# A change to a kernel

A Trainium2 kernel in raw Bass for eight cores. Each change is traced through the code before it is run; then its result is given, and at the end why.

## The inputs

From the reference program:

~~~python
kernel_name = 'mk_xattn_ffn_d2_seqx_r8_b441b2'
~~~

The reference program's inputs, by name, type and shape, before any split over the cores:

~~~text
x: float32 [16, 64, 512]
ctx_4096: float32 [16, 64, 512]
pos_BxS2: int32 [16, 64]
mask_BxSxS2_ik0: int32 [16, 64, 64]
L0_xattn_Wq: float32 [512, 4096]
L0_xattn_Wk: float32 [512, 1024]
L0_xattn_Wv: float32 [512, 1024]
L0_xattn_Wo: float32 [4096, 512]
L0_ffn_w_gate: float32 [256, 512]
L0_ffn_s_wgate: float32 [256]
L0_ffn_w_up: float32 [256, 512]
L0_ffn_s_wup: float32 [256]
L0_ffn_w_down: float32 [512, 256]
L0_ffn_s_wdown: float32 [512]
L0_ffn_inv_gate: float32 [512]
L0_ffn_inv_up: float32 [512]
L0_ffn_inv_inter: float32 [256]
L1_xattn_Wq: float32 [1536, 512]
L1_xattn_Wk: float32 [384, 512]
L1_xattn_Wv: float32 [384, 512]
L1_xattn_Wo: float32 [512, 1536]
L1_ffn_gate: float32 [8, 16]
L1_ffn_kernel: float32 [512, 512]
L1_ffn_bias: float32 [512]
L1_ffn_lora_A: float32 [16, 32, 512]
L1_ffn_lora_B: float32 [16, 512, 32]
L1_ffn_lora_A_shared: float32 [32, 512]
L1_ffn_lora_B_shared: float32 [512, 32]
~~~

## The kernel

This version passes the check below. Parts that the changes do not touch are left out, as marked.

~~~python
from contextlib import ExitStack
import concourse.bass as bass
from concourse import mybir
P = 128
F32 = mybir.dt.float32
F32R = mybir.dt.float32r
BF16 = mybir.dt.bfloat16
I32 = mybir.dt.int32
U32 = mybir.dt.uint32
ALU = mybir.AluOpType
ACT = mybir.ActivationFunctionType
AX = mybir.AxisListType.X
CORES = 8
B, S, E = 16, 64, 512
NB = B // CORES
KE = E // P
# ... lines 17 to 22 left out
NLORA, RANK = 16, 32
HIDDEN = -1e18
LEFT, RIGHT = slice(0, E // 2), slice(E // 2, E)
D0, G0 = 128, 8
D1, G1 = 96, 4
HPG = 4
# ... lines 29 to 33 left out
GROUPS = G0 + G1
RAW_SLOTS, RING_SLOTS = 9, 3
UNITS_SPLIT = (0, 1, 2, 3, 4, 5, 6)
SECOND_SPLIT = ["KX", "r0", "VX", "r1", "r2", "r3"]
CHUNKS = [("K0", P, KE, E)]
OUT_LAG = 4
SIDE = ["V0", None, "K1", "V1"] + [f"o{_g}" for _g in range(G0)]
for _g in range(G0):
    _beside = [(SIDE[_g], P, KE, E)] if SIDE[_g] else []
    _query = [(f"q{_g}", P, KE, HPG * D0)]
    CHUNKS += _query + _beside if _g else _beside + _query
CHUNKS += [("o4", P, KE, E)]
CHUNKS += [("DN", P, INTER // P, E), ("o5", P, KE, E), ("o6", P, KE, E), ("GU", P, KE, 2 * INTER), ("o7", P, KE, E)]
CHUNKS += [("KX", P, KE, G1 * D1), ("VX", P, KE, G1 * D1)]
CHUNKS += [(f"r{_g}", P, KE, HPG * D1) for _g in range(G1)] + [("A", P, KE, E), ("B", P, KE, E)]
CHUNKS += [(f"p{_g}", P, THIRDS, E) for _g in range(G1)] + [("KN", P, KE, E)]
NAMES = [c[0] for c in CHUNKS]
# ... lines 51 to 57 stand in the diff
USED = [f"o{_u}" for _u in UNITS_SPLIT] + SECOND_SPLIT
# ... lines 59 to 65 stand in the diff
ROW_PARTS = [("inv_gate", E), ("inv_up", E), ("inv_inter", INTER), ("s_gate_up", 2 * INTER), ("s_down", E), ("bias", E)]
def row_at(part):
    at = 0
    for name, n in ROW_PARTS:
        if name == part:
            return at, n
        at += n
def need(eng, sem, value):
    if value > 0:
        eng.wait_ge(sem, value)
def build(nc, x, ctxT, pos, mask, table, rows, gcol, eye32, las, lbs, w, out):
    with ExitStack() as ctx:
# ... lines 78 to 81 left out
        def bank(name, n=1):
            return ctx.enter_context(nc.psum_tensor(name, [P, n, 512], F32))
        raw = sb("raw", [P, RAW_SLOTS, 2048])
        ring_h = sb("ring_h", [P, RING_SLOTS, 2048], F32R)
        ring_l = sb("ring_l", [P, RING_SLOTS, 2048], F32R)
        kept = sb("kept", [P, 2, KE * G1 * D1])
        ctx_f = sb("ctx_f", [P, KE, P])
        x_f = sb("x_f", [P, KE, P])
        xres = sb("xres", [P, E])
        xn = sb("xn", [P, E])
# ... lines 92 to 95 left out
        ident = sb("ident", [P, P])
# ... lines 97 to 107 left out
        q_int = sb("q_int", [P, 2, KE, P], F32R)
        ae = sb("ae", [P, KE, 2 * RANK])
        be = sb("be", [P, E])
        ax = sb("ax", [P, P])
        gates = sb("gates", [P, NLORA * RANK // P])
        eyes = sb("eyes", [P, RANK])
# ... lines 114 to 117 left out
        rstd = sb("rstd", [P, 1])
# ... lines 119 to 130 left out
        ps_t = bank("ps_t")[:, 0, :]
        ps_s = bank("ps_s")[:, 0, :]
        ps_p = bank("ps_p")[:, 0, :]
        ps_a = bank("ps_a", 2)
        ps_y = bank("ps_y")[:, 0, :]
        raw_loaded = [[sem(f"raw_loaded{i}_{h}") for h in range(2)] for i in range(RAW_SLOTS)]
        k0_loaded = [sem(f"k0_loaded{k}") for k in range(KE)]
        kept_loaded = [[sem(f"kept_loaded{i}_{h}") for h in range(2)] for i in range(len(KEPT))]
        s = {n: sem(n) for n in [
            "ctx_loaded", "x_loaded", "pos_loaded", "mask_loaded", "rope_loaded", "lora_loaded", "stored",
            "raw_used", "down_used", "w_scaled", "w_hi", "w_lo",
# ... lines 142 to 149 stand in the diff
        r_loaded = {n: sem(f"{n}_loaded") for n, _ in ROW_PARTS}
        taken = [s["proj_taken0"], s["proj_taken1"]]
        gate_xs, up_xs = sm[:, 0, :], sm[:, 1, :]
        xb = xn[:, 0:E // 2].bitcast(BF16)
# ... lines 154 to 160 stand in the diff
        k0T = kT[:, :].rearrange("p (g n) -> p g n", g=G0)
        k1T = kT[:, :].rearrange("p (g c n) -> p g c n", g=G1, c=2)
        def v1(t):
            return t[:, 0:NB * G1 * D1].rearrange("p (b n) -> p b n", b=NB)
        def raw_view(name):
            rows_, blocks, cols = SHAPE[name]
            at = kept[:, KEPT.index(name), :] if name in KEPT else raw[:, RAWS.index(name) % RAW_SLOTS, :]
            return at[0:rows_, 0:blocks * cols].rearrange("p (k n) -> p k n", k=blocks)
        def parts(name):
            rows_, blocks, cols = SHAPE[name]
            both = (t[0:rows_, SPLIT.index(name) % RING_SLOTS, 0:blocks * cols] for t in (ring_h, ring_l))
            return tuple(t.rearrange("p (k n) -> p k n", k=blocks) for t in both)
        def used(name):
            if name == "GU":
                return f["up_mm"], 1
            if name == "DN":
                return f["down"], 2
            if name in USED:
                return s["ring_used"], USED.index(name) + 1
            return s["raw_used"], WHOLE.index(name) + 1
# ... lines 181 to 183 left out
        def halves_done(name, h):
            return 2 * SPLIT.index(name) + h + 1
        def split_done(eng, name):
            eng.wait_ge(s["w_lo"], halves_done(name, 1))
        def proj(name, cols=512):
            return ps_proj[:, PROJ.index(name) % 2, 0:cols]
        def proj_free(eng, name):
            n = PROJ.index(name)
            need(eng, taken[n % 2], n // 2)
        def proj_ready(name):
            if name in ("KX", "VX"):
                return s["proj_ready"], ("KX", "VX").index(name) + 1
            return used({"KL": "KX", "VL": "VX"}.get(name, name))
        def proj_out(name):
            n = PROJ.index(name)
# ... lines 199 to 201 left out
        def staged_free(eng, name):
            n = STAGED.index(name)
            if n >= 2:
                last = STAGED[n - 2]
                if last in ROTATED:
                    eng.wait_ge(s["rotated"], ROTATED.index(last) + 1)
                else:
                    eng.wait_ge(s["turn_ready"], TURNS.index(last) + 1)
        def scores_bank(u):
            return proj(f"r{G1 - 2}") if u == GROUPS - 1 else ps_s
        def x_halves():
            return [t[:, 0:E // 2].rearrange("p (k n) -> p k n", k=KE // 2) for t in (ps_t, ps_a[:, 1, :])]
# ... lines 214 to 221 stand in the diff
        def load_weight(sp, name):
            for h in range(2):
                if name in KEPT:
                    sp.dma_start(half(raw_view(name), h), half(w[name], h)).then_inc(kept_loaded[KEPT.index(name)][h], 16)
                    continue
                n = RAWS.index(name)
                if n >= RAW_SLOTS and h == 0:
                    last = RAWS[n - RAW_SLOTS]
                    if last in WHOLE:
                        sp.wait_ge(s["raw_used"], WHOLE.index(last) + 1)
                    elif last in FOLDED:
                        sp.wait_ge(s["fold_mm"], FOLDED.index(last) + 1)
                    else:
                        split_done(sp, last)
                sp.dma_start(half(raw_view(name), h), half(w[name], h)).then_inc(raw_loaded[n % RAW_SLOTS][h], 16)
        def loaded(name, h):
            if name in KEPT:
                return kept_loaded[KEPT.index(name)][h], 16
            n = RAWS.index(name)
            return raw_loaded[n % RAW_SLOTS][h], 16 * (n // RAW_SLOTS + (n % RAW_SLOTS != 0))
        @block.sync
        def _(sp):
            sp.dma_start(pos_raw[:, :], pos).then_inc(s["pos_loaded"], 16)
            sp.dma_start(ctx_f[:, :, :], ctxT).then_inc(s["ctx_loaded"], 16)
            for k in range(KE):
                sp.dma_start(raw_view("K0")[:, k, :], w["K0"][:, k, :]).then_inc(k0_loaded[k], 16)
            sp.dma_start(xres[:, :], x).then_inc(s["x_loaded"], 16)
            for h in range(2):
                sp.dma_start(mask_raw[64 * h:64 * h + 64, :], mask).then_inc(s["mask_loaded"], 16)
            for name in NAMES[1:]:
                load_weight(sp, name)
                for part in {"q7": ["s_down"], "VX": ["inv_gate", "inv_up", "inv_inter", "s_gate_up"], "p3": ["bias"]}.get(name, []):
                    at, n = row_at(part)
                    sp.dma_start(row[part][:, :], rows[at:at + n].partition_broadcast(P)).then_inc(r_loaded[part], 16)
                if name == "B":
                    for dst, src in [(gates[:, :], gcol), (eyes[:, :], eye32), (be[RANK:2 * RANK, :], lbs),
                                     (ae[:, :, RANK:2 * RANK], las.rearrange("p (k n) -> p k n", k=KE))]:
                        sp.dma_start(dst, src).then_inc(s["lora_loaded"], 16)
            for n, (_, cc) in enumerate(out_parts()):
                sp.wait_ge(s["out_ready"], n + 1)
                sp.dma_start(out[:, cc], xres[:, cc]).then_inc(s["stored"], 16)
            sp.wait_ge(s["stored"], 16 * OUT_PARTS)
        def pe_whole(pe, job, name, src, which=(0, 1)):
            w_ = raw_view(name)
            n = SHAPE[name][2]
            for h in which:
                if h == 0:
                    proj_free(pe, job)
                pe.wait_ge(*loaded(name, h))
                for k in (2 * h, 2 * h + 1):
                    last = pe.matmul(proj(job, n), src[:, k, :], w_[:, k, :], start=k == 0, stop=k == KE - 1)
            if 1 in which:
                last.then_inc(s["raw_used"] if job in WHOLE else s["proj_ready"], 1)
        def pe_split(pe, job, name, which=(0, 1)):
            wh, wl = parts(name)
            n = SHAPE[name][2]
            for h in which:
                if h == 0:
                    proj_free(pe, job)
# ... lines 281 to 292 stand in the diff
            w_ = raw_view(name)
            for h in which:
                if h == 0:
                    proj_free(pe, name)
                if name != "K0":
                    pe.wait_ge(*loaded(name, h))
                for k in (2 * h, 2 * h + 1):
                    if name == "K0":
                        pe.wait_ge(k0_loaded[k], 16)
                    for i in range(HPG):
                        last = pe.matmul(proj(name)[:, i * P:i * P + P], w_[:, k, i * P:i * P + P], src[:, k, :],
# ... lines 304 to 306 left out
        def pe_turn(pe, name, pieces):
            n = TURNS.index(name)
            need(pe, s["turn_taken"], n)
            pe.wait_ge(s["ident_ready"], 1)
            for i, src in enumerate(pieces):
                last = pe.transpose(ps_t[0:src.shape[1], i * P:i * P + P], src, ident[:, :])
# ... lines 313 to 316 left out
        def pe_turn_x(pe, name, n):
            if name != "x0":
                need(pe, s["turn_taken"], TURNS.index(name))
            pe.wait_ge(s["ident_ready"], 1)
            for h, ps in enumerate(x_halves()):
                if name == "x2" and h:
                    pe.wait_ge(s["x_centred"], 1)
                else:
                    pe.wait_ge(s["x_normed"], {"x0": 1, "x2": 3, "x3": 4}[name] + h)
                for i in range(KE // 2):
                    k = KE // 2 * h + i
                    last = pe.transpose(ps[:, i, :], xn[:, k * P:k * P + P], ident[:, :])
                last.then_inc(s["x0_turned"] if name == "x0" else s["turn_ready"] if h else s["x_half"], 1)
        def x_copied(eng, n, h):
            if n == 1:
                eng.wait_ge(s["x_copied_act"], h + 1)
            else:
                eng.wait_ge(*((s["x_copied_act"], n + 1) if h else (s["x_copied"], n - 1)))
        def pe_scores(pe, u):
# ... lines 336 to 343 left out
            else:
                pe.wait_ge(s["turn_taken"], TURNS.index(f"r{u - G0}") + 1)
                pe.wait_ge(*(proj_out(f"r{G1 - 2}") if u == GROUPS - 1 else (s["exps"], 4 * u)))
# ... lines 347 to 358 left out
        def pe_attend(pe, u):
# ... lines 360 to 373 left out
            last.then_inc(s["attn"], 1)
        def out_weights(u):
            return f"o{u}" if u < G0 else f"p{u - G0}"
        def pe_output(pe, u, blocks=range(HPG)):
            name = out_weights(u)
            n = SHAPE[name][1]
            pe.wait_ge(s["at_taken"], u + 1)
            need(pe, s["at_taken_dve"], u - G0 + 1)
            if name in SPLIT:
                wh, wl = parts(name)
                for k in blocks:
                    pe.wait_ge(s["w_lo"], halves_done(name, k // 2))
                    pe.matmul(ps_y, at_h[:, u % 3, k, :], wh[:, k, :], start=False, stop=False)
                    pe.matmul(ps_y, at_h[:, u % 3, k, :], wl[:, k, :], start=False, stop=False)
                pe.wait_ge(s["at_lo"], u + 1)
                for k in blocks:
                    last = pe.matmul(ps_y, at_l[:, u % 3, k, :], wh[:, k, :], start=False, stop=u == G0 - 1 and k == n - 1)
                if n - 1 in blocks:
                    last.then_inc(s["ring_used"], 1)
                return
            for k in blocks:
                if k >= n:
                    continue
                if k % 2 == 0:
                    pe.wait_ge(*loaded(name, k // 2))
                last = pe.matmul(ps_y, at[:, u % 2, k, :], raw_view(name)[:, k, :], start=False, stop=u in (G0 - 1, GROUPS - 1) and k == n - 1)
# ... lines 400 to 408 left out
        def pe_fold(pe, name):
            n = FOLDED.index(name)
            if n == 0:
                pe.wait_ge(s["lora_loaded"], 64)
                pe.wait_ge(s["turn_taken"], TURNS.index("r3") + 1)
            need(pe, s["fold_taken"], n)
            pe.wait_ge(s["folded"], n + 1)
            if n:
                last = pe.matmul(ps_t[0:RANK, :], eyes[:, :], raw_view(name)[:, 0, :], start=True, stop=True)
            else:
# ... lines 419 to 424 stand in the diff
                if m == 0 and k % (KE // 2) == 0:
                    pe.wait_ge(f["qT_gate_ok"], k // (KE // 2) + 1)
                pe.matmul(ps_a[:, m, 0:INTER], q_int[:, m, k, :], high[:, k, cc], start=k == 0, stop=False)
                last = pe.matmul(ps_a[:, m, 0:INTER], q_int[:, m, k, :], low[:, k, cc], start=False, stop=k == KE - 1)
            return last
        def pe_warm(pe, n, ps=ps_p):
            for _ in range(n):
                pe.matmul(ps[:, 0:P], ident[:, :], ident[:, :], start=True, stop=True)
        def pe_warm_after(pe, ps, *steps):
# ... lines 434 to 436 left out
        def pe_residual(pe):
            pe.matmul(ps_y, ident[:, :], xres[:, :], start=True, stop=False)
        @block.tensor
        def _(pe):
# ... lines 441 to 446 left out
            for i in range(2):
                last = pe.transpose(ps_s[:, i * P:i * P + P], rope[:, i * D0:i * D0 + D0], ident[:, :])
# ... lines 449 to 453 left out
            x_copied(pe, 1, 1)
            pe_heads(pe, "q0", x_f)
            pe_heads(pe, "q1", x_f)
            pe_scores(pe, 0)
            for i in range(2, G0):
                pe_heads(pe, f"q{i}", x_f, (0,))
                if i > 2:
                    pe_scores(pe, i - 1)
                pe_heads(pe, f"q{i}", x_f, (1,))
# ... lines 463 to 493 left out
            pe.wait_ge(s["turn_taken"], TURNS.index("KX") + 1)
# ... lines 495 to 514 left out
            pe.wait_ge(s["turn_taken"], TURNS.index("inter") + 1)
            for n, (dst, cc) in enumerate(out_parts(ps_p)):
                for k in range(INTER // P):
                    pe.matmul(dst, iqT_int[:, k, :], dn_h[:, k, cc], start=k == 0, stop=False)
                    last = pe.matmul(dst, iqT_int[:, k, :], dn_l[:, k, cc], start=False, stop=k == INTER // P - 1)
                last.then_inc(f["down"], 1)
            pe_warm(pe, 4, ps_a[:, 0, :])
            pe.wait_ge(s["x_added"], 2)
            pe_residual(pe)
            pe_turn_x(pe, "x2", 2)
            pe_split(pe, "KL", "KX")
            pe_split(pe, "r0", "r0")
            pe_turn_staged(pe, "KL", D1)
            pe_split(pe, "VL", "VX", (0,))
            pe_turn_staged(pe, "r0", D1)
            pe_split(pe, "VL", "VX", (1,))
            pe_scores(pe, G0)
            pe_split(pe, "r1", "r1")
            pe_split(pe, "r2", "r2", (0,))
            pe_turn_staged(pe, "r1", D1)
            pe_split(pe, "r2", "r2", (1,))
            pe_scores(pe, G0 + 1)
            pe_probsT(pe, G0)
            pe_turn_staged(pe, "r2", D1)
            pe_split(pe, "r3", "r3", (0,))
            pe_attend(pe, G0)
            pe_split(pe, "r3", "r3", (1,))
            pe_scores(pe, G0 + 2)
            pe_turn_staged(pe, "r3", D1)
# ... lines 544 to 553 left out
            pe_output(pe, G0 + 1, (2,))
            pe_probsT(pe, G0 + 3)
            pe_output(pe, G0 + 2, (0, 1))
            pe_attend(pe, G0 + 3)
            pe_output(pe, G0 + 2, (2,))
            pe_fold(pe, "B")
            pe_output(pe, G0 + 3)
            pe_warm(pe, WARM_LAST)
            pe.wait_ge(s["fold_taken"], 2)
# ... lines 563 to 593 stand in the diff
            else:
                act.wait_ge(*loaded(name, h))
            n = SPLIT.index(name)
            if n >= RING_SLOTS:
                act.wait_ge(*used(SPLIT[n - RING_SLOTS]))
            act.activation(half(parts(name)[0], h), half(raw_view(name), h), ACT.Copy).then_inc(s["w_hi"], 1)
        def act_x_copy(act):
            for h, ps in enumerate(x_halves()):
                act.wait_ge(s["x0_turned"], h + 1)
# ... lines 603 to 610 stand in the diff
        def act_v0(act, i):
            act.wait_ge(*proj_ready(f"V{i}"))
            act.activation(v[:, 512 * i:512 * i + 512], proj(f"V{i}"), ACT.Copy).then_inc(taken[PROJ.index(f"V{i}") % 2], 1)
        def act_qT(act, u):
            name, dim = f"r{u - G0}", D1
            act.wait_ge(s["turn_ready"], TURNS.index(name) + 1)
            need(act, s["scores"], u - 1)
            act.activation(qT[0:dim, u % 2, :].rearrange("p (b h q) -> p h b q", b=NB, h=HPG),
                           ps_t[0:dim, :].rearrange("p (h b q) -> p h b q", b=NB, h=HPG), ACT.Copy).then_inc(s["turn_taken"], 1)
        def act_exp(act, u, which=range(4)):
# ... lines 621 to 625 left out
            for i in which:
                dst = sm[:, u % 2, i * n:i * n + n]
                act.activation(dst, dst if u < G0 else scores_bank(u)[:, i * n:i * n + n], ACT.Exp, bias=negmax[:, u % 2, i:i + 1],
                               accum_out=sums[:, u % 2, i:i + 1]).then_inc(s["exps"], 1)
        def act_pT(act, u):
            n = 256 if u < G0 else 512
            act.wait_ge(s["probsT"], u + 1)
            need(act, s["attn"], u)
            act.activation(pT[:, 0:n], ps_p[:, 0:n], ACT.Copy).then_inc(s["pT_taken"], 1)
        def attn_ends(u, b):
            if u < G0:
                dst = at_h[:, u % 3, :, :] if u in UNITS_SPLIT else at[:, u % 2, :, :]
                return [(dst.rearrange("p h (b q) -> p b h q", b=NB),
                         ps_a[:, :, 0:256].rearrange("p b (h q) -> p b h q", h=HPG))]
            dst = at[:, u % 2, :, S * b:S * b + S]
            src = ps_a[:, b, 0:256].rearrange("p (h q) -> p h q", h=HPG)
            n = P - D1
            return [(dst[0:D1, 0:THIRDS, :], src[0:D1, 0:THIRDS, :])] + \
                   [(dst[D1:P, i, :], src[n * i:n * i + n, THIRDS, :]) for i in range(THIRDS)]
        def attn_free(eng, u):
            if u in UNITS_SPLIT and u >= 3:
                eng.wait_ge(*used(out_weights(u - 3)))
            elif u >= G0 + 1:
                eng.wait_ge(*used(out_weights(u - 2)))
        def act_attn(act, u):
            act.wait_ge(s["attn"], u + 1)
            attn_free(act, u)
            for dst, src in attn_ends(u, 0):
                last = act.activation(dst, src, ACT.Copy)
            last.then_inc(s["at_taken"], 1)
        def act_k1T(act, name, src):
            act.wait_ge(s["turn_ready"], TURNS.index(name) + 1)
            act.wait_ge(s["scores"], G0)
            act.activation(k1T[0:D1, :, src, :], ps_t[0:D1, :].rearrange("p (g n) -> p g n", g=G1), ACT.Copy)\
               .then_inc(s["turn_taken"], 1)
# ... lines 661 to 663 left out
        def act_v1(act, job, src):
            act.wait_ge(*proj_ready(job))
            act.wait_ge(s["attn"], G0)
            if job == "VL":
                act.wait_ge(s["ln_rstd"], 3)
            for dst, ps, scale in v1_ends(job, src, v):
                last = act.activation(dst, ps, ACT.Copy, scale=scale if job == "VL" else 1.0)
            last.then_inc(taken[PROJ.index(job) % 2], 1)
        def act_keys(act, name):
            act.wait_ge(*proj_ready(name))
            staged_free(act, name)
            if name == "KL":
                act.wait_ge(s["ln_rstd"], 3)
            act.activation(staged_at(name)[:, 0:G1 * D1], proj(name, G1 * D1), ACT.Copy, scale=rstd[:, :] if name == "KL" else 1.0)\
               .then_inc(taken[PROJ.index(name) % 2], 1)
        @block.scalar
        def _(act):
            act.wait_ge(s["rope_turned"], 1)
            act.activation(ropeT[:, :, :], ps_s[:, 0:2 * P].rearrange("p (c n) -> p c n", c=2), ACT.Copy).then_inc(s["rope_ready"], 1)
# ... lines 683 to 705 left out
            for name in ("GU", "DN", "KX"):
# ... lines 707 to 710 left out
            act.wait_ge(s["ln_rstd"], 2)
            act.activation(xb[:, RIGHT], centred[:, RIGHT], ACT.Copy, scale=rstd[:, :]).then_inc(f["xb_act"], 1)
            act_keys(act, "KX")
            act_k1T(act, "KX", 0)
            act.activation(xres[:, :], ps_y, ACT.Copy).then_inc(f["residual"], 1)
            act.wait_ge(f["rscale"], 1)
            act.activation(up_xs, up_xs, ACT.Copy, scale=rscale[:, 1:2], bias=ROUND).then_inc(f["q_up"], 1)
            for h, ps in enumerate(gate_halves()):
                act.wait_ge(f["qT_gate"], h + 1)
                act.activation(q_int[:, 0, KE // 2 * h:KE // 2 * h + KE // 2, :], ps, ACT.Copy, bias=-ROUND).then_inc(f["qT_gate_ok"], 1)
# ... lines 721 to 723 left out
            for h in range(2):
                act_hi(act, "r0", h)
            act.wait_ge(s["turn_ready"], TURNS.index("inter") + 1)
            act.activation(iqT_int, ps_t[:, 0:INTER].rearrange("p (k n) -> p k n", k=INTER // P), ACT.Copy, bias=-ROUND)\
               .then_inc(s["turn_taken"], 1)
            act_v1(act, "VX", 0)
            for h in range(2):
                act_hi(act, "VX", h)
            act_centre(act)
            act_x(act, "x2")
            act_keys(act, "KL")
            act_hi(act, "r1", 0)
            act_hi(act, "r1", 1)
            act_k1T(act, "KL", 1)
            act_hi(act, "r2", 0)
            act_qT(act, G0)
            act_hi(act, "r2", 1)
            act_v1(act, "VL", 1)
            act_hi(act, "r3", 0)
            act_hi(act, "r3", 1)
            act_exp(act, G0)
            act_qT(act, G0 + 1)
            act_pT(act, G0)
# ... lines 747 to 768 stand in the diff
        def half_lo(eng, name, h):
            eng.wait_ge(s["w_hi"], halves_done(name, h))
            ph, pl = parts(name)
            return sub_lo(eng, half(pl, h), half(raw_view(name), h), half(ph, h))
        def dve_lo(dve, name, *which):
            for h in which:
                half_lo(dve, name, h).then_inc(s["w_lo"], 1)
        def dve_norm(dve, n, beside=()):
            src = ps_y if n in (2, 4) else xres
            if n == 3:
                dve.wait_ge(s["ln_stats"], 4)
                dve.bn_aggr(mv[:, :], stats[:, :, :]).then_inc(s["ln_aggr"], 1)
            else:
                dve.bn_stats(stats[:, 0, :], src[:, :]).then_inc(s["ln_stats"], 1)
                dve.wait_ge(s["ln_stats"], {1: 1, 2: 2, 4: 5}[n])
                dve.bn_aggr(mv[:, :], stats[:, 0, :]).then_inc(s["ln_aggr"], 1)
            dve.wait_ge(s["ln_aggr"], n)
            for cc in {3: (LEFT,), 4: (LEFT, RIGHT)}.get(n, ()):
                dve.tensor_scalar(xn[:, cc], src[:, cc], mv[:, 0:1], None, ALU.subtract).then_inc(s["x_normed"], 1)
            dve.tensor_scalar(veps[:, :], mv[:, 1:2], EPS, None, ALU.add).then_inc(s["ln_veps"], 1)
            for work in beside:
                work()
            if n >= 3:
                return
            if n == 2:
                dve.tensor_scalar(centred, src[:, :], mv[:, 0:1], None, ALU.subtract).then_inc(f["centred"], 1)
                dve.wait_ge(f["centred"], 1)
                dve.wait_ge(s["ln_rstd"], 2)
                dve.tensor_scalar(xb[:, LEFT], centred[:, LEFT], rstd[:, :], None, ALU.mult).then_inc(f["xb"], 1)
                return
# ... lines 799 to 820 stand in the diff
            n = STAGED.index(name)
            half_d = D0 // 2
            if name == "K0":
                dve.wait_ge(s["rope_ready"], 1)
            dve.wait_ge(*proj_ready(name))
            staged_free(dve, name)
            dve.tensor_tensor(heads(staged_at(name)), heads(proj(name)), ropeT[:, 0, :].unsqueeze(1).to_broadcast([P, HPG, P]), ALU.mult)
            for i in range(2):
                to, of = slice(half_d * i, half_d * i + half_d), slice(half_d - half_d * i, D0 - half_d * i)
                last = dve.tensor_tensor(heads(sines[to, n % 2, :]), heads(proj(name)[of, :]),
                                         ropeT[to, 1, :].unsqueeze(1).to_broadcast([half_d, HPG, P]), ALU.mult)
            last.then_inc(taken[PROJ.index(name) % 2], 1)
        def dve_mask(dve):
            dve.wait_ge(s["mask_loaded"], 32)
            dve.tensor_scalar(mask_add[:, :], mask_raw[:, :], 0.0, HIDDEN, ALU.is_equal, ALU.mult).then_inc(s["mask_ready"], 1)
            dve.wait_ge(s["mask_ready"], 1)
        def dve_max(dve, u):
            dve.wait_ge(s["scores"], u + 1)
            if u < G0:
                need(dve, s["probsT"], u - 1)
                v = sm[:, u % 2, 0:256].rearrange("p (a n) -> p a n", a=2)
                dve.scalar_tensor_tensor(v, ps_s[:, 0:256].rearrange("p (a n) -> p a n", a=2), SCALE0,
                                         mask_add[:, :].unsqueeze(1).to_broadcast([P, 2, NB * S]), ALU.mult, ALU.add)\
# ... lines 844 to 846 left out
            src = sm[:, u % 2, 0:256] if u < G0 else scores_bank(u)
            dve.tensor_reduce(negmax[:, u % 2, :], src.rearrange("p (a n) -> p a n", a=4), AX, ALU.max, negate=True).then_inc(s["rowmax"], 1)
# ... lines 849 to 852 left out
        def dve_rows_lo(dve, u):
            dve.wait_ge(s["at_taken"], u + 1)
            lo, hi = (t[:, u % 3, :, :].rearrange("p h (b q) -> p b h q", b=NB) for t in (at_l, at_h))
            sub_lo(dve, lo, ps_a[:, :, 0:256].rearrange("p b (h q) -> p b h q", h=HPG), hi).then_inc(s["at_lo"], 1)
        def dve_attn(dve, u):
            dve.wait_ge(s["attn"], u + 1)
            attn_free(dve, u)
            for dst, src in attn_ends(u, 1):
                last = dve.tensor_copy(dst, src)
            last.then_inc(s["at_taken_dve"], 1)
        def dve_query(dve, i):
            name = f"r{i}"
            dve.wait_ge(*proj_ready(name))
            dve.wait_ge(s["ln_rstd"], 3)
            staged_free(dve, name)
            dve.tensor_scalar(staged_at(name)[:, 0:HPG * D1], proj(name, HPG * D1), rstd[:, :], SCALE1, ALU.mult, ALU.mult)\
               .then_inc(taken[PROJ.index(name) % 2], 1)
        def dve_position(dve):
# ... lines 871 to 873 left out
            dve.tensor_scalar(pos_f[:, 1:2], pos_f[:, 0:1], 0.0, float(MAX_POS), ALU.is_lt, ALU.mult).then_inc(s["pos_step"], 1)
            dve.wait_ge(s["pos_step"], 2)
            dve.tensor_tensor(pos_f[:, 0:1], pos_f[:, 0:1], pos_f[:, 1:2], ALU.add).then_inc(s["pos_step"], 1)
            dve.wait_ge(s["pos_step"], 3)
            dve.tensor_scalar(pos_at[:, :], pos_f[:, 0:1], 0.0, float(MAX_POS - 1), ALU.max, ALU.min).then_inc(s["pos_step"], 1)
        def dve_scales(dve, at, n):
            dve.wait_ge(f["amax"], at.stop)
            dve.tensor_scalar(qscale[:, at], amax[:, at], 1.0 / QMAX, 1e-8, ALU.mult, ALU.max).then_inc(f["scale"], 1)
            dve.wait_ge(f["scale"], n)
            dve.reciprocal(rscale[:, at], qscale[:, at]).then_inc(f["rscale"], 1)
            dve.wait_ge(f["rscale"], n)
        def dve_feed_forward(dve):
# ... lines 886 to 888 left out
            dve.tensor_tensor(gate_xs, xb, row["inv_gate"][:, :], ALU.mult).then_inc(f["xs_gate"], 1)
# ... lines 890 to 894 left out
            for h in range(2):
                v = gate_xs[:, E // 2 * h:E // 2 * h + E // 2]
                dve.tensor_scalar(v, v, rscale[:, 0:1], ROUND, ALU.mult, ALU.add).then_inc(f["q_gate"], 1)
            dve.wait_ge(f["qT_up"], 1)
            dve.tensor_scalar(q_int[:, 1, :, :], ps_t.rearrange("p (k n) -> p k n", k=KE), -ROUND, None, ALU.add).then_inc(f["qT_up_ok"], 1)
            dve.wait_ge(f["gate_mm"], 1)
            dve.wait_ge(r_loaded["s_gate_up"], 16)
            dve.scalar_tensor_tensor(g_out, ps_a[:, 0, 0:INTER], qscale[:, 0:1], row["s_gate_up"][:, 0:INTER], ALU.mult, ALU.mult).then_inc(f["gate"], 1)
            dve.wait_ge(f["gate"], 1)
            dve.tensor_tensor(gs_out, g_out, row["s_gate_up"][:, INTER:2 * INTER], ALU.mult).then_inc(f["gate_s"], 1)
            dve.wait_ge(f["up_mm"], 1)
            dve.wait_ge(f["gate_s"], 1)
            dve.scalar_tensor_tensor(u_out, ps_a[:, 1, 0:INTER], qscale[:, 1:2], gs_out, ALU.mult, ALU.mult).then_inc(f["up"], 1)
            dve.wait_ge(f["up"], 1)
            dve.wait_ge(f["sigmoid"], 1)
            dve.tensor_tensor(i_out, u_out, e_out, ALU.mult).then_inc(f["inter"], 1)
# ... lines 911 to 916 left out
            dve.tensor_tensor(xi, inter_b, row["inv_inter"][:, :], ALU.mult).then_inc(f["xs_inter"], 1)
# ... lines 918 to 920 left out
            dve.tensor_scalar(xi, xi, rscale[:, 2:3], ROUND, ALU.mult, ALU.add).then_inc(f["iq"], 1)
            dve_lo(dve, "r0", 0, 1)
            dve.wait_ge(f["residual"], 1)
            for n, (src, cc) in enumerate(out_parts(ps_p)):
                dve.wait_ge(f["down"], n + 1)
                dve.scalar_tensor_tensor(xres[:, cc], src, qscale[:, 2:3], xres[:, cc], ALU.mult, ALU.add).then_inc(s["x_added"], 1)
                dve.wait_ge(s["x_added"], n + 1)
                dve.bn_stats(stats[:, n, :], xres[:, cc]).then_inc(s["ln_stats"], 1)
        @block.vector
        def _(dve):
            dve.memset(mhalf[:, :], -0.5).then_inc(s["mhalf_set"], 1)
            dve_position(dve)
            for padded in (be, ax):
                dve.memset(padded[2 * RANK:P, :], 0.0).then_inc(s["pad_zero"], 1)
# ... lines 935 to 955 left out
            dve_lo(dve, "o5", 0)
            dve_rinv(dve, G0 - 1)
            dve_lo(dve, "o5", 1)
            dve_rows_lo(dve, G0 - 2)
            dve_lo(dve, "o6", 0, 1)
            dve_lo(dve, "GU", 0, 1)
            dve_lo(dve, "DN", 0, 1)
            dve_lo(dve, "KX", 0, 1)
            dve.wait_ge(*used("o7"))
# ... lines 965 to 971 stand in the diff
            dve_lo(dve, "r1", 1)
            dve_lo(dve, "r2", 0, 1)
            dve_max(dve, G0)
            dve_lo(dve, "r3", 0)
            dve_query(dve, 1)
            dve_lo(dve, "r3", 1)
            dve_rinv(dve, G0)
            dve_query(dve, 2)
            dve_max(dve, G0 + 1)
            dve_rinv(dve, G0 + 1)
# ... lines 982 to 1002 stand in the diff
            pool.tensor_tensor(rstd[:, :], veps[:, :], mhalf[:, :], ALU.pow).then_inc(s["ln_rstd"], 1)
        def pool_rotate(pool, name):
            pool.wait_ge(*proj_out(name))
            n = STAGED.index(name)
            if name[0] == "q":
                u = int(name[1:])
                need(pool, s["scores"], u - 1)
                dst = qT[:, u % 2, :].rearrange("p (b h q) -> p h b q", b=NB, h=HPG)
                cosines, sines_ = (t[:, n % 2, :].rearrange("p (h b q) -> p h b q", b=NB, h=HPG) for t in (staged, sines))
            else:
                at = int(name[1:])
                dst = k0T[:, HPG * at:HPG * at + HPG, :]
                cosines, sines_ = (t[:, n % 2, :].rearrange("p (h n) -> p h n", h=HPG) for t in (staged, sines))
            pool.tensor_tensor(dst, cosines, sines_, ALU.add).then_inc(s["rotated"], 1)
        def pool_scale(pool, name, h, scales):
            pool.wait_ge(r_loaded["s_down"], 16)
            pool.wait_ge(*loaded(name, h))
            v = half(raw_view(name), h)
            pool.tensor_tensor(v, v, scales[:, :].unsqueeze(1).to_broadcast([P, v.shape[1], v.shape[2]]), ALU.mult).then_inc(s["w_scaled"], 1)
        def pool_weigh(pool, name, c):
            pool.wait_ge(s["lora_loaded"], 64)
            pool.wait_ge(*loaded(name, c // (KE // 2)))
            t = raw_view(name)[:, c, :]
            pool.tensor_scalar(t, t, gates[:, c:c + 1], None, ALU.mult).then_inc(s["weighted"], 1)
        def pool_sum(pool, name):
            n = FOLDED.index(name)
            t = raw_view(name)
            pool.wait_ge(s["weighted"], 6 * n + 4)
            pool.tensor_tensor(t[:, 0, :], t[:, 0, :], t[:, 2, :], ALU.add).then_inc(s["weighted"], 1)
            pool.tensor_tensor(t[:, 1, :], t[:, 1, :], t[:, 3, :], ALU.add).then_inc(s["weighted"], 1)
            pool.wait_ge(s["weighted"], 6 * n + 6)
            pool.tensor_tensor(t[:, 0, :], t[:, 0, :], t[:, 1, :], ALU.add).then_inc(s["folded"], 1)
        def pool_probs(pool, u):
# ... lines 1036 to 1038 left out
            pool.tensor_tensor(v, v, rinv[:, u % 2, :].unsqueeze(2).to_broadcast([P, 4, n]), ALU.mult).then_inc(s["probs"], 1)
        @block.gpsimd
        def _(pool):
            pool.memset(ident[:, :], 0.0).then_inc(s["ident_zero"], 1)
            pool.wait_ge(s["ident_zero"], 1)
            pool.affine_select(out=ident[:, :], in_=ident[:, :], compare_op=ALU.not_equal, fill=1.0, base=0,
# ... lines 1045 to 1064 left out
            for cc, done in ((LEFT, f["xb"]), (RIGHT, f["xb_act"])):
                pool.wait_ge(done, 1)
                pool.wait_ge(r_loaded["inv_up"], 16)
                pool.tensor_tensor(up_xs[:, cc], xb[:, cc], row["inv_up"][:, cc], ALU.mult).then_inc(f["xs_up"], 1)
# ... lines 1069 to 1082 left out
def kernel(x, ctx_4096, pos_BxS2, mask_BxSxS2_ik0, L0_xattn_Wq, L0_xattn_Wk, L0_xattn_Wv, L0_xattn_Wo, L0_ffn_w_gate,
# ... lines 1084 to 1122 left out
    for core in range(CORES):
# ... lines 1124 to 1139 left out
~~~

## The check

Each version is built for the chip and then run in the instruction-level simulator with its race detector on. The run must end, and the outputs must be finite and agree with the reference within bounds. A version can fail by a data race, a semaphore race, a deadlock, NaN or inf, wrong values, a read of memory that it has not written, or a refusal by the build. The simulator fills memory that was never written with NaN and refuses most reads of bytes that still belong to an earlier tile.

## Change 1, to the kernel above

~~~diff
--- before.py
+++ after.py
@@ -51,7 +51,7 @@
 SHAPE = {c[0]: c[1:] for c in CHUNKS}
 WHOLE = ["K0", "V0", "q0", "q1", "q2", "K1", "q3", "V1"] + [f"q{_g}" for _g in range(OUT_LAG, G0)]
 WHOLE += [f"o{_u}" for _u in range(G0) if _u not in UNITS_SPLIT]
-WHOLE += [f"p{_g}" for _g in range(G1)] + ["KN"]
+WHOLE += [f"p{_g}" for _g in range(G1)]
 KEPT = ["KX", "VX"]
 RAWS = [n for n in NAMES if n not in KEPT]
 SPLIT = [f"o{_u}" for _u in UNITS_SPLIT] + ["GU", "DN"] + SECOND_SPLIT
@@ -59,7 +59,7 @@
 FOLDED = ["A", "B"]
 PARTS = [(n, h) for n in SPLIT for h in range(2)]
 KEYS_QUERIES = ["K0", "q0", "q1", "q2", "K1"] + [f"q{g}" for g in range(3, G0)]
-PROJ = [n for n in WHOLE if n[0] in "KVq" and n != "KN"] + ["KX", "VX", "KL", "r0", "VL", "r1", "r2", "r3"]
+PROJ = [n for n in WHOLE if n[0] in "KVq"] + ["KX", "VX", "KL", "r0", "VL", "r1", "r2", "r3"]
 TURNS = ["KX", "inter", "x2", "KL", "r0", "r1", "r2", "r3", "x3"]
 ROTATED = KEYS_QUERIES
 STAGED = KEYS_QUERIES + ["KX", "KL", "r0", "r1", "r2", "r3"]
@@ -142,8 +142,8 @@
             "ident_zero", "pad_zero", "ident_ready", "mhalf_set", "pos_step", "mask_ready", "rope_turned", "rope_ready", "x0_turned", "x_copied",
             "x_copied_act", "proj_ready", "proj_taken0", "proj_taken1", "rotated", "x_half", "turn_ready", "turn_taken",
             "scores", "scores_taken", "rowmax", "exps", "rinv", "probs", "probsT", "pT_taken",
-            "attn", "at_lo", "x2_lo", "ring_used", "at_taken", "at_taken_dve", "x_added", "ln_stats", "ln_aggr", "ln_veps", "ln_rstd", "x_normed", "x_centred",
-            "weighted", "folded", "fold_mm", "fold_taken", "ax", "ax_copied", "x_biased", "y_final", "out_ready"]}
+            "attn", "at_lo", "rows_lo", "ring_used", "at_taken", "at_taken_dve", "x_added", "ln_stats", "ln_aggr", "ln_veps", "ln_rstd", "x_normed", "x_centred",
+            "weighted", "folded", "fold_mm", "fold_taken", "kernel_hi", "kernel_lo", "ae_hi", "ae_lo", "ax_copied", "ax_turned", "adapted", "y_added", "x_biased", "y_final", "out_ready"]}
         f = {n: sem(f"ffn_{n}") for n in [
             "centred", "xb", "xb_act", "xs_gate", "xs_up", "amax", "scale", "rscale", "q_gate", "q_up", "qT_gate", "qT_up",
             "qT_gate_ok", "qT_up_ok", "gate_mm", "up_mm", "residual", "gate", "gate_s", "up", "sigmoid", "inter", "clipped", "xs_inter", "iq", "down"]}
@@ -154,7 +154,8 @@
         g_out, u_out = sines[:, 0, 0:INTER], sines[:, 0, INTER:2 * INTER]
         e_out, i_out = sines[:, 1, 0:INTER], sines[:, 1, INTER:2 * INTER]
         gs_out = xn[:, E // 2:E]
-        x2_h, x2_l = q_int[:, 0, :, :], q_int[:, 1, :, :]
+        rows_h, rows_l = q_int[:, 0, :, :], q_int[:, 1, :, :]
+        ax_rows = xn[:, 0:2 * RANK]
         centred = sines[:, 1, :]
         inter_b = mask_add[:, 0:INTER // 2].bitcast(BF16)
         iqT_int = iq_int[:, :].rearrange("p (k n) -> p k n", k=INTER // P)
@@ -214,8 +215,15 @@
         def gate_halves():
             return [t[:, 0:E // 2].rearrange("p (k n) -> p k n", k=KE // 2) for t in (ps_p, ps_s)]
         def out_parts(other=ps_y):
-            n = E // 2 if other is not ps_y else E * 3 // 4
-            return [(ps_s[:, 0:n], slice(0, n)), (other[:, 0:E - n], slice(n, E))]
+            n = E // 2
+            return [(ps_s[:, 0:n], LEFT), (other[:, 0:n], RIGHT)]
+        def adapter_parts():
+            return [(ps_t[:, 0:E // 2], LEFT), (ps_a[:, 0, 0:E // 2], RIGHT)]
+        def kernel_parts(m):
+            n = E // 2 + (2 * RANK if m == 0 else 0)
+            return [t[:, m, 0:KE * n].rearrange("p (k n) -> p k n", k=KE) for t in (ring_h, ring_l)]
+        def kernel_place(eng, m):
+            eng.wait_ge(*used(SPLIT[len(SPLIT) - RING_SLOTS + m]))
         def factor_A():
             return ps_t[:, 0:KE * RANK].rearrange("p (k n) -> p k n", k=KE)
         block = ctx.enter_context(nc.Block())
@@ -281,12 +289,12 @@
                 pe.wait_ge(*((s["x_copied_act"], 3) if h else (s["x_copied"], 1)))
                 pe.wait_ge(s["w_lo"], halves_done(name, h))
                 for k in (2 * h, 2 * h + 1):
-                    pe.matmul(proj(job, n), x2_h[:, k, :], wh[:, k, :], start=k == 0, stop=False)
-                    pe.matmul(proj(job, n), x2_h[:, k, :], wl[:, k, :], start=False, stop=False)
+                    pe.matmul(proj(job, n), rows_h[:, k, :], wh[:, k, :], start=k == 0, stop=False)
+                    pe.matmul(proj(job, n), rows_h[:, k, :], wl[:, k, :], start=False, stop=False)
             for h in which:
-                pe.wait_ge(s["x2_lo"], h + 1)
+                pe.wait_ge(s["rows_lo"], h + 1)
                 for k in (2 * h, 2 * h + 1):
-                    last = pe.matmul(proj(job, n), x2_l[:, k, :], wh[:, k, :], start=False, stop=k == KE - 1)
+                    last = pe.matmul(proj(job, n), rows_l[:, k, :], wh[:, k, :], start=False, stop=k == KE - 1)
             if 1 in which:
                 last.then_inc(s["ring_used"], 1)
         def pe_heads(pe, name, src, which=(0, 1)):
@@ -419,6 +427,20 @@
                 for k in range(KE):
                     last = pe.matmul(ps_t[:, k * RANK:k * RANK + RANK], raw_view(name)[:, 0, k * P:k * P + P], eyes[:, :], start=True, stop=True)
             last.then_inc(s["fold_mm"], 1)
+        def pe_kernel_high(pe, m, dst):
+            high, low = kernel_parts(m)
+            pe.wait_ge(s["kernel_lo"], m + 1)
+            for k in range(KE):
+                if k % (KE // 2) == 0:
+                    x_copied(pe, 3, k // (KE // 2))
+                pe.matmul(dst, rows_h[:, k, :], high[:, k, :], start=k == 0, stop=False)
+                pe.matmul(dst, rows_h[:, k, :], low[:, k, :], start=False, stop=False)
+        def pe_kernel_low(pe, m, dst):
+            high, _ = kernel_parts(m)
+            for k in range(KE):
+                pe.wait_ge(s["rows_lo"], 3 + k // (KE // 2))
+                last = pe.matmul(dst, rows_l[:, k, :], high[:, k, :], start=False, stop=k == KE - 1)
+            return last
         def pe_gate_up(pe, m, high, low):
             cc = slice(INTER * m, INTER * m + INTER)
             for k in range(KE):
@@ -563,31 +585,19 @@
             pe.wait_ge(s["pad_zero"], 2)
             pe.wait_ge(s["lora_loaded"], 64)
             pe_turn_x(pe, "x3", 3)
-            halves = out_parts()
-            def adapt(k):
-                return pe.matmul(ps_p[0:2 * RANK, 0:P], ae[:, k, :], x_f[:, k, :], start=k == 0, stop=k == KE - 1)
-            def kernel(n, ks):
-                dst, cc = halves[n]
-                for k in ks:
-                    if n == 0 and k % (KE // 2) == 0:
-                        pe.wait_ge(*loaded("KN", k // (KE // 2)))
-                    pe.matmul(dst, x_f[:, k, :], raw_view("KN")[:, k, cc], start=k == 0, stop=False)
-            def lora_out(n):
-                dst, cc = halves[n]
-                pe.matmul(dst, ax[:, :], be[:, cc], start=False, stop=True).then_inc(s["y_final"], 1)
-            x_copied(pe, 3, 0)
-            adapt(0)
-            adapt(1)
-            kernel(0, (0, 1))
-            x_copied(pe, 3, 1)
-            adapt(2)
-            adapt(3).then_inc(s["ax"], 1)
-            kernel(0, (2, 3))
+            pe.wait_ge(s["ae_lo"], 1)
+            dst = ps_s[:, 0:E // 2 + 2 * RANK]
+            pe_kernel_high(pe, 0, dst)
+            pe_kernel_low(pe, 0, dst).then_inc(s["y_final"], 1)
+            pe.wait_ge(s["x_biased"], 1)
+            dst = ps_y[:, 0:E // 2]
+            pe_kernel_high(pe, 1, dst)
             pe.wait_ge(s["ax_copied"], 1)
-            lora_out(0)
-            pe.wait_ge(s["x_biased"], 1)
-            kernel(1, range(KE))
-            lora_out(1)
+            pe.transpose(ps_p[0:2 * RANK, 0:P], ax_rows, ident[:, :]).then_inc(s["ax_turned"], 1)
+            pe_kernel_low(pe, 1, dst).then_inc(s["y_final"], 1)
+            pe.wait_ge(s["ax_copied"], 2)
+            for dst, cc in adapter_parts():
+                pe.matmul(dst, ax[:, :], be[:, cc], start=True, stop=True).then_inc(s["adapted"], 1)
         def act_hi(act, name, h):
             if name == "DN":
                 act.wait_ge(s["w_scaled"], h + 1)
@@ -603,8 +613,19 @@
                 act.activation(x_f[:, KE // 2 * h:KE // 2 * h + KE // 2, :], ps, ACT.Copy).then_inc(s["x_copied_act"], 1)
         def act_x(act, name):
             act.wait_ge(s["turn_ready"], TURNS.index(name) + 1)
-            act.activation((x2_h if name == "x2" else x_f)[:, KE // 2:KE, :], x_halves()[1], ACT.Copy,
-                           scale=-1.0 if name == "x2" else 1.0).then_inc(s["x_copied_act"], 1)
+            act.activation(rows_h[:, KE // 2:KE, :], x_halves()[1], ACT.Copy, scale=-1.0 if name == "x2" else 1.0).then_inc(s["x_copied_act"], 1)
+        def act_kernel_hi(act, m):
+            for h in range(2):
+                act.wait_ge(*loaded("KN", h))
+            kernel_place(act, m)
+            act.activation(kernel_parts(m)[0][:, :, 0:E // 2], raw_view("KN")[:, :, (LEFT, RIGHT)[m]], ACT.Copy).then_inc(s["kernel_hi"], 1)
+        def act_factor_A(act):
+            act.wait_ge(s["fold_mm"], 1)
+            act.activation(ae[:, :, 0:RANK], factor_A(), ACT.Copy).then_inc(s["fold_taken"], 1)
+            act.wait_ge(s["fold_taken"], 1)
+            act.wait_ge(s["lora_loaded"], 64)
+            kernel_place(act, 0)
+            act.activation(kernel_parts(0)[0][:, :, E // 2:], ae[:, :, :], ACT.Copy).then_inc(s["ae_hi"], 1)
         def act_centre(act):
             act.wait_ge(s["ln_aggr"], 3)
             act.activation(xn[:, RIGHT], xres[:, RIGHT], ACT.Identity, bias=mv[:, 0:1], scale=-1.0).then_inc(s["x_centred"], 1)
@@ -747,22 +768,25 @@
             act_qT(act, G0 + 2)
             act_exp(act, G0 + 1)
             act_attn(act, G0)
+            act_kernel_hi(act, 0)
             act_qT(act, G0 + 3)
             act_pT(act, G0 + 1)
             act_exp(act, G0 + 2)
+            act_kernel_hi(act, 1)
             act_attn(act, G0 + 1)
             act_exp(act, G0 + 3, (0, 1))
             act_pT(act, G0 + 2)
             act_exp(act, G0 + 3, (2, 3))
             act_attn(act, G0 + 2)
-            act.wait_ge(s["fold_mm"], 1)
-            act.activation(ae[:, :, 0:RANK], factor_A(), ACT.Copy).then_inc(s["fold_taken"], 1)
+            act_factor_A(act)
             act_pT(act, G0 + 3)
             act_attn(act, G0 + 3)
             act.wait_ge(s["fold_mm"], 2)
             act.activation(be[0:RANK, :], ps_t[0:RANK, :], ACT.Copy).then_inc(s["fold_taken"], 1)
             act_x(act, "x3")
-            act.wait_ge(s["ax"], 1)
+            act.wait_ge(s["y_final"], 1)
+            act.activation(ax_rows, ps_s[:, E // 2:E // 2 + 2 * RANK], ACT.Copy).then_inc(s["ax_copied"], 1)
+            act.wait_ge(s["ax_turned"], 1)
             act.activation(ax[0:2 * RANK, :], ps_p[0:2 * RANK, 0:P], ACT.Copy).then_inc(s["ax_copied"], 1)
         def sub_lo(eng, dst, src, hi):
             return eng.tensor_tensor(dst, src, hi.bitcast(F32), ALU.subtract)
@@ -799,22 +823,26 @@
             dve.wait_ge(s["ln_rstd"], n)
             for cc in (LEFT, RIGHT):
                 dve.tensor_scalar(xn[:, cc], src[:, cc], mv[:, 0:1], rstd[:, :], ALU.subtract, ALU.mult).then_inc(s["x_normed"], 1)
-        def dve_x2(dve):
+        def dve_rows(dve, n):
             left, right = slice(0, KE // 2), slice(KE // 2, KE)
-            dve.wait_ge(s["x_half"], 1)
-            dve.tensor_copy(x2_h[:, left, :], x_halves()[0]).then_inc(s["x_copied"], 1)
-            dve.wait_ge(s["x_copied"], 1)
-            sub_lo(dve, x2_l[:, left, :], x_halves()[0], x2_h[:, left, :]).then_inc(s["x2_lo"], 1)
-            dve.wait_ge(s["x_copied_act"], 3)
-            dve.scalar_tensor_tensor(x2_l[:, right, :], x_halves()[1], -1.0, x2_h[:, right, :].bitcast(F32), ALU.mult, ALU.subtract).then_inc(s["x2_lo"], 1)
-            dve.wait_ge(s["x2_lo"], 2)
+            at_left, at_right = x_halves()
+            dve.wait_ge(s["x_half"], n - 1)
+            dve.tensor_copy(rows_h[:, left, :], at_left).then_inc(s["x_copied"], 1)
+            dve.wait_ge(s["x_copied"], n - 1)
+            sub_lo(dve, rows_l[:, left, :], at_left, rows_h[:, left, :]).then_inc(s["rows_lo"], 1)
+            dve.wait_ge(s["x_copied_act"], n + 1)
+            dve.scalar_tensor_tensor(rows_l[:, right, :], at_right, -1.0 if n == 2 else 1.0, rows_h[:, right, :].bitcast(F32), ALU.mult, ALU.subtract)\
+               .then_inc(s["rows_lo"], 1)
+            dve.wait_ge(s["rows_lo"], 2 * (n - 1))
             dve.engine_nop().then_inc(s["turn_taken"], 1)
-        def dve_x3(dve):
-            dve.wait_ge(s["x_half"], 2)
-            dve.tensor_copy(x_f[:, 0:KE // 2, :], x_halves()[0]).then_inc(s["x_copied"], 1)
-            dve.wait_ge(s["x_copied_act"], 4)
-            dve.wait_ge(s["x_copied"], 2)
-            dve.engine_nop().then_inc(s["turn_taken"], 1)
+        def dve_kernel_lo(dve, m):
+            dve.wait_ge(s["kernel_hi"], m + 1)
+            high, low = (t[:, :, 0:E // 2] for t in kernel_parts(m))
+            sub_lo(dve, low, raw_view("KN")[:, :, (LEFT, RIGHT)[m]], high).then_inc(s["kernel_lo"], 1)
+        def dve_factor_lo(dve):
+            dve.wait_ge(s["ae_hi"], 1)
+            high, low = (t[:, :, E // 2:] for t in kernel_parts(0))
+            sub_lo(dve, low, ae[:, :, :], high).then_inc(s["ae_lo"], 1)
         def heads(ap):
             return ap.rearrange("p (h n) -> p h n", h=HPG)
         def dve_rope(dve, name):
@@ -965,7 +993,7 @@
             dve_norm(dve, 2)
             dve_feed_forward(dve)
             dve_norm(dve, 3)
-            dve_x2(dve)
+            dve_rows(dve, 2)
             dve_lo(dve, "VX", 0, 1)
             dve_lo(dve, "r1", 0)
             dve_query(dve, 0)
@@ -982,21 +1010,28 @@
             dve_attn(dve, G0)
             dve_query(dve, 3)
             dve_max(dve, G0 + 2)
+            dve_kernel_lo(dve, 0)
             dve_rinv(dve, G0 + 2)
             dve_max(dve, G0 + 3)
             dve_attn(dve, G0 + 1)
+            dve_kernel_lo(dve, 1)
             dve_rinv(dve, G0 + 3)
             dve_attn(dve, G0 + 2)
+            dve_factor_lo(dve)
             dve_attn(dve, G0 + 3)
             dve.wait_ge(s["raw_used"], WHOLE.index("p3") + 1)
             dve_norm(dve, 4)
-            dve_x3(dve)
+            dve_rows(dve, 3)
             dve.wait_ge(r_loaded["bias"], 16)
             dve.tensor_tensor(xres[:, :], ps_y, row["bias"][:, :], ALU.add).then_inc(s["x_biased"], 1)
             dve.wait_ge(s["x_biased"], 1)
             dve.wait_ge(s["ln_rstd"], 4)
-            for n, (src, cc) in enumerate(out_parts()):
-                dve.wait_ge(s["y_final"], n + 1)
+            for (src, cc), done in zip(out_parts(), ((s["ax_copied"], 1), (s["y_final"], 2))):
+                dve.wait_ge(*done)
+                dve.scalar_tensor_tensor(xres[:, cc], src, rstd[:, :], xres[:, cc], ALU.mult, ALU.add).then_inc(s["y_added"], 1)
+            for n, (src, cc) in enumerate(adapter_parts()):
+                dve.wait_ge(s["adapted"], n + 1)
+                dve.wait_ge(s["y_added"], n + 1)
                 dve.scalar_tensor_tensor(xres[:, cc], src, rstd[:, :], xres[:, cc], ALU.mult, ALU.add).then_inc(s["out_ready"], 1)
         def pool_root(pool, n):
             pool.wait_ge(s["ln_veps"], n)
~~~

### Trace

1. Hunks in order.
 - `WHOLE` and `PROJ`: KN leaves `WHOLE`, and the KN filter leaves `PROJ`.
 - Semaphores: `x2_lo` becomes `rows_lo`, `ax` goes, and `kernel_hi`, `kernel_lo`, `ae_hi`, `ae_lo`, `ax_turned`, `adapted`, `y_added` appear.
 - `q_int` is named `rows_h`/`rows_l`; `ax_rows` is `xn[:, 0:64]`.
 - `out_parts` becomes two halves; `adapter_parts` (`ps_t`, `ps_a` bank 0), `kernel_parts` (ring slots 0 and 1) and `kernel_place` are new.
 - `pe_split`: renames.
 - New `pe_kernel_high`/`pe_kernel_low`, and a new PE tail.
 - ACT: `act_x` writes only `rows_h`; `act_kernel_hi` and `act_factor_A` are new; the tail makes two `ax` copies.
 - DVE: `dve_rows(n)` replaces x2/x3; `dve_kernel_lo` and `dve_factor_lo` are new; the tail adds in two rounds.

2. Do the lists keep their counts? KN was last in `WHOLE`, so no other index moves. `PROJ` already excluded KN. The wait `raw_used` at `WHOLE.index("p3") + 1` is unchanged, and the old KN matmuls incremented no `raw_used`. No printed line of the new version asks `used("KN")`.

3. KN load. Counting `RAWS`: r0 is 22, r1 23, r3 25, A 26, B 27, p0 28, p3 31, KN 32. Slot 32 % 9 = 5, earlier tenants 5, 14, 23. The load waits `split_done(sp, "r1")`, which is `w_lo` 26. `loaded("KN", h)` is 16 * (3 + 1) = 64, and four tenants give 64. SP's earlier waits (DN, GU, o7, r0, r1) need nothing that ACT does after `act_kernel_hi`. The load cannot be held by its reader.

4. Ring slots. `SPLIT` is o0..o6 (0-6), GU 7, DN 8, KX 9, r0 10, VX 11, r1 12, r2 13, r3 14. `kernel_place(0)` names `SPLIT[12]` = r1, slot 0; `kernel_place(1)` names r2, slot 1. In `USED`, r1 is index 10, value 11, and r2 is value 12. The PE increments `ring_used` for o0..o6 (7), then KL 8, r0 9, VL 10, r1 11, r2 12, in that order. The increment sits on the last matmul, and the Trainium skill's TensorE page says matmuls complete in program order, so reads of high and low are both done. DVE's read of the old high precedes `w_lo`, which the PE waited for. DVE writes the new low only after `kernel_hi`, so it inherits ACT's wait. Slot 0 holds 4 * 320 = 1280 of 2048 words, slot 1 holds 1024.

5. Is every word of slot 0 written before the PE reads 320 columns? High 0:256 comes from `act_kernel_hi(0)`, low 0:256 from `dve_kernel_lo(0)`; high 256:320 from `act_factor_A`, low from `dve_factor_lo`. `ae` columns 0:32 are waited through `fold_taken` 1, columns 32:64 through `lora_loaded` 64. PE waits `ae_lo` 1 and `kernel_lo` 1. All four regions are covered, directly or through the DVE wait on `ae_hi`/`kernel_hi`. The ring is F32R and `sub_lo` bitcasts the high operand, so shapes [P,4,256] and [P,4,64] agree.

6. Could the new waits make a cycle? ACT: attn 8, kernel_hi 0, qT 11, pT 9, exp 10, kernel_hi 1, attn 9. `ring_used` 12 comes before `pe_attend(pe, G0)` on the PE, hence before ACT even passes attn 8. DVE: max 10, kernel_lo 0, rinv 10, max 11, attn 9, kernel_lo 1. Kernel_lo 1 needs exp 10, which needs `rowmax` already made by max 10. Factor_lo sits after attn 10 and needs `fold_mm` 1. The position of `pe_fold(pe, "A")` is left out, but it lies before `pe_output(pe, G0 + 1, (2,))`, if PE order follows the printed B fold. ACT already waited for it before pT 11, and the only later DVE item is attn 11, which depends on probsT 11, after that point. Rinv 11, which feeds the Pool, precedes factor_lo. No cycle is visible.

7. `dve_rows(3)` counts. `x_half` reaches 1 at x2, 2 at x3; the wait is n-1 = 2. `x_copied` goes to 2. `x_copied_act` gets 2 from `act_x_copy`, 3 from x2, 4 from x3; the wait is n+1 = 4. `rows_lo` gives 3 and 4; PE waits 3 for k = 0, 1 and 4 for k = 2, 3. For n=2 the values 1, 2 match `pe_split`. Sign: x3 copies with scale 1.0 and subtracts from 1.0 times the source; x2 has -1.0 in both. ACT and DVE share `ps_a` bank 1, but DVE reads it only after the ACT copy. The write of `rows_h` follows r3's matmuls, because the x3 transposes that signal come later on the PE.

8. Banks in the PE tail. Kernel 0 goes to `ps_s[:, 0:320]`, inside 512 words, `start` at k=0 and `stop` at the last low matmul. Kernel 1 goes to `ps_y[:, 0:256]` after `x_biased` 1, so DVE's reading of `ps_y` has ended. Does the transpose into `ps_p` inside that open group clear its bits? It is another bank, and the PSUM page confines the zero region to one bank. `ps_p` was last read by ACT's pT 11, before attend 11.

9. Does ACT's read of `ps_s[:, 256:320]` collide with DVE's read of `ps_s[:, 0:256]`? The PSUM page counts read against read as a collision. DVE waits `(s["ax_copied"], 1)`, raised by that very ACT copy, so they are sequential. The PE writes `ps_s` no more. DVE's `ps_y` read waits `y_final` 2.

10. `ax_rows` overlays `xn`. Its last readers are the x3 transposes; ACT writes after `y_final` 1, behind them. The transpose waits `ax_copied` 1: input [128,64], output [64,128], correct. ACT copies to `ax[0:64]` after `ax_turned` 1; rows 64:128 are zeroed and `pad_zero` 2 is waited. The adapter matmuls wait `ax_copied` 2. They overwrite `ps_t`, whose DVE reads ended by `rows_lo` 3, and `ps_a` bank 0, whose ACT attn read was waited by `at_taken`. `be` is waited by `fold_taken` 2.

11. DVE end. `xres` is written, then `x_biased` waited; each half is added under `y_added`, then the adapter adds wait `adapted` n+1 and `y_added` n+1. Each sum is scaled by rstd, matching rstd * (xK + (xA)B) + bias. `out_ready` 1 and 2 match SP's LEFT and RIGHT. `out_parts(ps_p)` in the feed-forward gives the same halves as before.

12. Legality: each DVE instruction has one PSUM tensor at most; ACT writes F32R to SBUF. Semaphores grow by six net. Left-out lines might mention an old name such as `x2_h`; that cannot be seen.

13. Weighing: no fault was met. The riskiest access is the reuse of ring slots 0 and 1 by KN, closed by `eng.wait_ge(*used(SPLIT[len(SPLIT) - RING_SLOTS + m]))`. Next is the shared `ps_s` bank, closed by the `ax_copied` wait. The forecast is a pass.

Verdict before the run: it passes the check (chance of passing: 90 in 100).

### Result

The version passed the check. It also gave the right result on a Trainium2 chip.

## Why change 1 passed

A near version failed with a data race:

~~~text
PsumBankConflict: PSUM bank conflict (core 0): Activation READ(ps_s) and the earlier DVE READ(ps_s) both use PSUM bank 3, partitions 0-31, and nothing orders them: the earlier instruction is DVE instruction #180 and engine Activation is only synchronized with DVE instructions through #177.
[cut]
~~~

From that version to this one:

~~~diff
--- before.py
+++ after.py
@@ -1027,6 +1027,6 @@
             dve.wait_ge(s["x_biased"], 1)
             dve.wait_ge(s["ln_rstd"], 4)
-            for n, (src, cc) in enumerate(out_parts()):
-                dve.wait_ge(s["y_final"], n + 1)
+            for (src, cc), done in zip(out_parts(), ((s["ax_copied"], 1), (s["y_final"], 2))):
+                dve.wait_ge(*done)
                 dve.scalar_tensor_tensor(xres[:, cc], src, rstd[:, :], xres[:, cc], ALU.mult, ALU.add).then_inc(s["y_added"], 1)
             for n, (src, cc) in enumerate(adapter_parts()):
~~~

The weak point is the bank of `ps_s` in the tail. `pe_kernel_low(pe, 0, dst).then_inc(s["y_final"], 1)` finishes 320 columns: 0:256 are half of the output, which DVE reads, and 256:320 are the adapter's product, which ACT copies to `ax_rows`. ACT starts on `act.wait_ge(s["y_final"], 1)`.

The near version let DVE start on the same count, `dve.wait_ge(s["y_final"], n + 1)` with n = 0. The PE was then ordered before both readers, but neither reader before the other. The message says so: Activation READ(ps_s) and DVE READ(ps_s) in bank 3, DVE instruction #180, Activation synchronized only through #177. The pair is the `ax_rows` copy and the first `y_added` add: the changed line alters the wait of that add alone. The numbers fit too, since after the second `rows_lo` instruction (#177), which the PE waited for, come the `engine_nop`, the bias add and then this add (#180).

Disjoint columns do not help. The deciding rule is in the Trainium skill's PSUM page: two engines may not use one bank and quadrant at once, reads against reads included.

This version gives DVE's first part `(s["ax_copied"], 1)`, a count that the ACT copy itself raises, so DVE follows ACT and, through it, the PE. The second part is in `ps_y`, which ACT does not read there, so `y_final` 2 is enough. The chip run was also right.

The trace in hindsight. Step 9 decided it: it asked about the read against the read in `ps_s` and closed it with `(s["ax_copied"], 1)`, the line that the near version lacks. Step 13 ranked ring-slot reuse above this bank.

Step 3 is false in "SP's earlier waits (DN, GU, o7, r0, r1)": the loads from A to p3 wait for DN, o5, o6, GU, o7 and r0, and r1 is the wait of KN itself. Its conclusion is unaffected.

Step 6 is too narrow in "the only later DVE item is attn 11": the `raw_used` wait, `dve_norm(dve, 4)`, `dve_rows(dve, 3)` and the tail also follow `dve_factor_lo`. They all come behind attn 11, so its conclusion stands.

Step 6 guessed the place of `pe_fold(pe, "A")`, which is left out, and step 12 left old names in unprinted lines open. The passing run settles both for this build: it ended and nothing was refused.

To carry over. When a change puts results for two engines into one PSUM bank, check that the two readers are ordered with each other, not only after the matmul that feeds both; disjoint columns do not separate them.
